# A change to a kernel

A Trainium2 kernel in raw Bass. Each change is traced through the code before it is run; then its result is given, and at the end why.

## The inputs

From the reference program:

~~~python
kernel_name = 'mk_decoder_postln_d1_seqx_r8_cbb2b7'
~~~

The reference program's inputs, by name, type and shape:

~~~text
x: float32 [32, 128, 128]
ctx_1024: float32 [32, 128, 128]
mask_Bx1xSxS2_bk1: bool [32, 1, 128, 128]
L0_attn_w_in: float32 [812, 128]
L0_attn_w_out: float32 [128, 256]
L0_attn_dt_bias: float32 [4]
L0_attn_D: float32 [4]
L0_xattn_Wq: float32 [128, 128]
L0_xattn_bq: float32 [128]
L0_xattn_Wk: float32 [128, 128]
L0_xattn_bk: float32 [128]
L0_xattn_Wv: float32 [128, 128]
L0_xattn_bv: float32 [128]
L0_xattn_Wo: float32 [128, 128]
L0_xattn_bo: float32 [128]
L0_ffn_gate_w: float32 [16, 128]
L0_ffn_gate_bias: float32 [16]
L0_ffn_Wg: float32 [16, 64, 128]
L0_ffn_Wu: float32 [16, 64, 128]
L0_ffn_Wd: float32 [16, 128, 64]
L0_ffn_Ws_g: float32 [128, 128]
L0_ffn_Ws_u: float32 [128, 128]
L0_ffn_Ws_d: float32 [128, 128]
~~~

## The kernel

This version passes the check below. Parts that the changes do not touch are left out, as marked.

~~~python
from contextlib import ExitStack
import concourse.bass as bass
from concourse import mybir
F32 = mybir.dt.float32
F32R = mybir.dt.float32r
BF16 = mybir.dt.bfloat16
U8 = mybir.dt.uint8
ALU = mybir.AluOpType
ACT = mybir.ActivationFunctionType
AX_X = mybir.AxisListType.X
P = 128
NSEQ = 32
GS = 4
NG = NSEQ // GS
GT = GS * P
D_INNER = 256
HEADS = 4
HD = D_INNER // HEADS
ROT = 32
PLAIN = P - ROT
# ... lines 21 to 28 left out
XD = P // XH
# ... lines 30 to 39 left out
class Sem:
    def __init__(self, ctx, nc, name, n=1, by=1):
        self.sem = ctx.enter_context(nc.semaphore(name))
# ... lines 43 to 45 left out
    def at(self, g, k=0):
        return (g * self.n + (2 * self.n + k + 1)) * self.by
class DmaSem:
    def __init__(self, ctx, nc, name, dmas=1):
        self.sem = [ctx.enter_context(nc.semaphore(f"{name}{k}")) for k in range(2)]
# ... lines 51 to 54 left out
    def at(self, g, par):
        return g * (self.step // 2) + self.step * (4 - par) // 2
# ... lines 57 to 68 left out
def bc(ap, shape):
    return ap.to_broadcast(shape)
def residual_dve(dve, g, bank, other, normed, done, passed, res, stats, mv, times=1.0):
    residual_sum(dve, g, bank, other, normed, done, res, times)
    statistics(dve, g, done, passed, res, stats, mv)
def residual_sum(dve, g, bank, other, normed, done, res, times=1.0):
# ... lines 75 to 77 left out
def statistics(dve, g, done, passed, res, stats, mv):
    dve.wait_ge(done.sem, done.at(g, 0))
    for b in range(GS):
        dve.bn_stats(stats[:, b, :], res[:, b, :]).then_inc(done.sem, 1)
    dve.wait_ge(done.sem, done.at(g, GS))
    dve.sem_inc(passed, 1)
    for b in range(GS):
        dve.bn_aggr(mv[:, b, :], stats[:, b, :]).then_inc(done.sem, 1)
def normalise_pool(pool, g, res_ready, done, res, mv, rstd, norm_c, out, out_free=None):
    pool.wait_ge(res_ready.sem, res_ready.at(g, 2 * GS))
    pool.tensor_tensor(rstd[:, :], mv[:, :, 1], norm_c[:, 0, :], ALU.add).then_inc(done.sem, 1)
    pool.tensor_tensor(res[:, :, :], res[:, :, :], bc(mv[:, :, 0:1], [P, GS, P]), ALU.subtract).then_inc(done.sem, 1)
# ... lines 90 to 94 left out
    pool.tensor_tensor(out, res[:, :, :], bc(rstd[:, :, None], [P, GS, P]), ALU.mult).then_inc(done.sem, 1)
# ... lines 96 to 100 left out
def projection_tensors(ctx, nc, t):
    def sb(name, shape, dt=F32):
        return ctx.enter_context(nc.sbuf_tensor(name, shape, dt))
    def sem(name, n=1):
        return Sem(ctx, nc, name, n)
# ... lines 106 to 112 left out
    a.dram = [nc.dram_tensor(n, (2, 2, KEPT, P, 2 * P), BF16, kind="Internal").ap() for n in ("q_scratch", "k_scratch")]
    a.first = sb("q_stack0", [P, 2, XH // 2, 2 * P], BF16), sb("k_stack0", [P, 2, XH // 2, 2 * P], BF16)
    a.ones = ctx.enter_context(nc.semaphore("k_stack0_ones"))
# ... lines 116 to 119 left out
    a.mm = sem("q_mm"), sem("k_mm")
# ... lines 121 to 128 left out
def x1T_hi(act, a, g, bank):
    act.wait_ge(a.p_x.sem, a.p_x.at(g))
    act.wait_ge(a.mm[0].sem, a.mm[0].at(g - 1))
    act.activation(a.xT_hl[:, 0, :], bank[:, :], ACT.Copy).then_inc(a.a_x.sem, 1)
# ... lines 133 to 135 left out
def x1T_lo(dve, a, g, bank):
    dve.wait_ge(a.a_x.sem, a.a_x.at(g))
    dve.tensor_tensor(a.xT_hl[:, 1, :], bank[:, :], a.xT_hl[:, 0, :].bitcast(F32), ALU.subtract).then_inc(a.v_x.sem, 1)
def part_first(act, a, g, par, which, bank):
    act.wait_ge(a.mm[which].sem, a.mm[which].at(g))
    act.wait_ge(a.stored[which].sem[1 - par], a.stored[which].at(g - 1, 1 - par))
    act.activation(a.part[which][:, 0, :], bank[:, :], ACT.Identity, bias=a.bqk[:, which:which + 1]).then_inc(a.act[which].sem, 1)
# ... lines 143 to 156 left out
        mm = pe.transpose(bank[:, b * P:(b + 1) * P], src[:, b, :], t["ident32"][:, :])
# ... lines 158 to 162 left out
        mm = pe.matmul(bank[:, :], a.wqk_hl[:, which, w, :], src[:, v, :], start=(n == 0), stop=(n == 2))
    mm.then_inc(a.mm[which].sem, 1)
def store_parts(sp, a, g, par, which):
# ... lines 166 to 168 left out
    part, rows, done = a.part[which], a.dram[which][par], a.stored[which].sem[par]
    first = 1 - which
    for half in range(2):
        tok = slice(half * 2 * P, half * 2 * P + 2 * P)
        sp.dma_start(rows[half, first:first + 3].rearrange("r p t -> p r t"), part[:, :, tok]).then_inc(done, 16)
    sp.dma_start(rows[:, 3 * which].rearrange("h p t -> p h t"), part[:, 0, :].rearrange("p (h t) -> p h t", h=2)).then_inc(done, 16)
def stack(sp, a, par, half, which, tile):
    rows = a.dram[which][par, half].rearrange("r (e j c) t -> j r e (c t)", e=XD, j=2)
# ... lines 177 to 182 left out
def mixer_output(pe, t, g, bank):
    pe.wait_ge(t["y_gated"].sem, t["y_gated"].at(g, 1))
    pe.wait_ge(t["x1_res"].sem, t["x1_res"].at(g - 1, 0))
    for b in range(GS):
        for k in range(2):
            mm = pe.matmul(bank[:, b * P:(b + 1) * P], t["y"][:, k, b * P:(b + 1) * P], t["w_out"][:, k, :],
                           start=(k == 0), stop=(k == 1))
    mm.then_inc(t["out_mm"].sem, 1)
def mixer(nc, t, d, psum, a):
    with ExitStack() as ctx:
        def sb(name, shape, dt=F32):
            return ctx.enter_context(nc.sbuf_tensor(name, shape, dt))
        def sem(name, n=1, by=1):
            return Sem(ctx, nc, name, n, by)
        ident, ident32, norm_c = t["ident"], t["ident32"], t["norm_c"]
        xT = t["x2"]
# ... lines 199 to 205 left out
        soft = sb("soft", [P, NSEQ, 2 * HEADS])
        gate = sb("gate", [P, NSEQ, HEADS])
        ngate = sb("ngate", [P, NSEQ, HEADS])
        shares = sb("shares", [P, NSEQ, 2, HEADS])
        gamma, beta = shares[:, :, 0, :], shares[:, :, 1, :]
        decay = sb("decay", [P, NSEQ, HEADS])
        alpha = sb("alpha", [P, NSEQ, HEADS])
        upto_s = sb("neg_sums", [P, NSEQ, HEADS])
        sum_rows = sb("sum_rows", [P, P])
        half_dt = sb("half_dt", [P, NSEQ, HEADS])
        th = sb("th", [P, NSEQ, ROT])
        w_loaded, const = sem("w_loaded", 1, 16), sem("const")
        wprep = sem("wprep")
        expo = sb("expo", [P, 2, HEADS, P])
        xhl = sb("xhl", [P, 2, 2, GS, P + 1], F32R)
        turns = sb("turns", [P, GS, HEADS, 2, ROT])
        ang, frac = sb("ang", [P, 2, GT]), sb("frac", [P, 2, GT])
        trig = sb("trig", [P, 2, GT])
        whole = trig
        s_hi, s_lo = sem("x_hi"), sem("x_lo")
        s_coef, s_share, s_alpha = (ctx.enter_context(nc.semaphore(n)) for n in ("exponents_pool", "shares_pool", "alpha_ready"))
        s_turns, s_theta, s_ang = sem("turns_ready", 2), sem("theta_mm", 2), sem("ang_ready", 2)
        s_whole, s_frac, s_trig = sem("whole_ready", 2), sem("frac_ready", 2), sem("trig_ready", 2)
        s_feat = sem("feat_mm", 6)
        s_hiz = sem("feat_act", 4)
        s_prod = sem("feat_dve", 8)
        s_row = [sem(f"row_loaded{b}", 1, 16) for b in range(GS)]
        s_sel = sem("row_causal", GS)
        s_sums, s_summed = (ctx.enter_context(nc.semaphore(n)) for n in ("sums_mm", "sums_copied"))
        s_stored = ctx.enter_context(nc.semaphore("rows_stored"))
        pool_passed = ctx.enter_context(nc.semaphore("mixer_pool_passed"))
# ... lines 237 to 259 stand in the diff
                act.wait_ge(s_frac.sem, s_frac.at(g, k))
                act.wait_ge(s_prod.sem, s_prod.at(g - 1, 3))
                act.activation(trig[:, k, :], frac[:, k, :], ACT.Sin, scale=TWO_PI).then_inc(s_trig.sem, 1)
        def split_hi(act, g, par):
            act.wait_ge(s_y.sem, s_y.at(g - 2, 3))
            act.sem_inc(act_passed, 1)
            act.activation(xhl[:, par, 0, :, 1:], xT[:, bass.ds(g * GS, GS), :], ACT.Copy).then_inc(s_hi.sem, 1)
        def steps_of(pool, g):
            pool.wait_ge(s_theta.sem, s_theta.at(g - 1, 1))
            for cs in range(2):
                pool.tensor_tensor(turns[:, :, :, cs, :],
                                   bc(th[:, bass.ds(g * GS, GS), None, :], [P, GS, HEADS, ROT]),
                                   bc(half_dt[:, bass.ds(g * GS, GS), :, None], [P, GS, HEADS, ROT]),
                                   ALU.mult).then_inc(s_turns.sem, 1)
        def fractions(dve, g):
            dve.wait_ge(s_ang.sem, s_ang.at(g, 1))
            dve.wait_ge(s_prod.sem, s_prod.at(g - 1, 3))
            dve.tensor_scalar(whole[:, :, :], ang[:, :, :], ROUND, -ROUND, ALU.add, ALU.add).then_inc(s_whole.sem, 2)
            dve.wait_ge(s_whole.sem, s_whole.at(g, 1))
            dve.wait_ge(s_trig.sem, s_trig.at(g - 1, 1))
            dve.tensor_tensor(frac[:, :, :], ang[:, :, :], whole[:, :, :], ALU.subtract).then_inc(s_frac.sem, 2)
        def split_lo(dve, g, par):
            dve.wait_ge(s_hi.sem, s_hi.at(g))
# ... lines 283 to 292 stand in the diff
                                   upto[:, :], start=True, stop=True)
# ... lines 294 to 300 stand in the diff
                m = (P, P, PLAIN, PLAIN, P, P)[c]
                w = w_feat[:, :, c, 0:m] if c < 4 else w_z[:, :, (c - 4) * P:(c - 3) * P]
                for n, (i, v) in enumerate(((0, 0), (0, 1), (1, 0))):
                    mm = pe.matmul(bank[0:m, :], w[:, i, :], xhl[:, par, v, :, 1:], start=(n == 0), stop=(n == 2))
                mm.then_inc(s_feat.sem, 1)
        def exponents(pool, half):
            dec = decay[:, HALVES[half], :]
            pool.tensor_tensor(dec, dec, soft[:, HALVES[half], 0:4], ALU.mult).then_inc(s_coef, 1)
        def coefficients(pool, half):
            seqs, dt = HALVES[half], soft[:, HALVES[half], 0:4]
            pool.tensor_tensor(gamma[:, seqs, :], gate[:, seqs, :], dt, ALU.mult).then_inc(s_share, 1)
            pool.wait_ge(s_share, 3 * half + 1)
            pool.tensor_tensor(ngate[:, seqs, :], dt, gamma[:, seqs, :], ALU.subtract).then_inc(s_share, 1)
        def sums(pe, half, bank):
            dec = decay[:, HALVES[half], :].rearrange("p b h -> p (b h)")
            pe.wait_ge(s_coef, half + 1)
            pe.matmul(bank[64 * half:64 * half + 64, 0:P], dec, upto[:, :], start=True, stop=True)
            pe.matmul(bank[:, P:P + 64], upto[:, :], dec, start=True, stop=True).then_inc(s_sums, 1)
        def sums_out(act, half, bank):
            rows_of = slice(64 * half, 64 * half + 64)
            act.wait_ge(s_sums, half + 1)
            act.activation(sum_rows[rows_of, :], bank[rows_of, 0:P], ACT.Copy).then_inc(s_summed, 1)
            act.activation(upto_s[:, HALVES[half], :].rearrange("p b h -> p (b h)"), bank[:, P:P + 64], ACT.Copy, scale=-1.0)\
                .then_inc(s_summed, 1)
        def store_sums(sp, half):
            rows_of = slice(64 * half, 64 * half + 64)
            sp.wait_ge(s_summed, 2 * half + 1)
            sp.dma_start(rows_dram[rows_of, :], sum_rows[rows_of, :]).then_inc(s_stored, 16)
        def load_row(sp, g, b):
            sp.wait_ge(s_exp.sem, s_exp.at(g - 1, HEADS * b + HEADS - 1))
            sp.dma_start(rows[:, b, :, :], rows_dram[bass.ds((g * GS + b) * HEADS, HEADS), :]
                         .rearrange("h t -> (h t)").partition_broadcast(P).rearrange("p (h t) -> p h t", h=HEADS))\
                .then_inc(s_row[b].sem, 16)
        def causal(pool, g, b):
            pool.wait_ge(s_row[b].sem, s_row[b].at(g))
            pool.sem_inc(pool_passed, 1)
            pool.affine_select(out=rows[:, b, :, :], in_=rows[:, b, :, :], compare_op=ALU.is_ge, fill=NEG, base=0,
                               pattern=[[0, HEADS], [1, P]], channel_multiplier=-1).then_inc(s_sel.sem, 1)
        def expos(act, g, b):
            act.wait_ge(s_sel.sem, s_sel.at(g, b))
            act.wait_ge(s_mix.sem, s_mix.at(g, b - 2))
            for h in range(HEADS):
                act.activation(expo[:, b % 2, h, :], rows[:, b, h, :], ACT.Exp,
# ... lines 344 to 347 left out
        def betas(pool, half):
# ... lines 349 to 351 left out
            pool.tensor_tensor(beta[:, seqs, :], ngate[:, seqs, :], alpha[:, seqs, :], ALU.mult).then_inc(s_share, 1)
        with ExitStack() as c1:
# ... lines 354 to 358 left out
            small = c1.enter_context(nc.sbuf_tensor("small", [P, NSEQ, SMALL], F32))
            e8 = c1.enter_context(nc.sbuf_tensor("e8", [P, NSEQ, 2 * HEADS], F32))
            s8 = c1.enter_context(nc.sbuf_tensor("s8", [P, NSEQ, 2 * HEADS], F32))
            q8 = c1.enter_context(nc.sbuf_tensor("q8", [P, NSEQ, 2 * HEADS], F32))
            p8 = c1.enter_context(nc.sbuf_tensor("p8", [P, NSEQ, 2 * HEADS], F32))
            wqk = c1.enter_context(nc.sbuf_tensor("wqk", [P, 2, P], F32))
            s_att = c1.enter_context(nc.semaphore("att_weights"))
            BIASED, DONE = (18, 36), (35, 53)
            s_xt = [c1.enter_context(nc.semaphore(f"xt_loaded{g}")) for g in range(NG)]
            s_mm = c1.enter_context(nc.semaphore("small_mm"))
            s_ev = c1.enter_context(nc.semaphore("small_copied"))
            s_act = c1.enter_context(nc.semaphore("small_act"))
            s_dve = c1.enter_context(nc.semaphore("small_dve"))
            s_pool = c1.enter_context(nc.semaphore("mixer_consts"))
            s_wl = c1.enter_context(nc.semaphore("mixer_weights"))
            s_win = c1.enter_context(nc.semaphore("w_in_loaded"))
            block = c1.enter_context(nc.Block())
            @block.sync
            def _(sp):
                sp.dma_start(w_in[:, :], d["w_inT"]).then_inc(s_win, 16)
                for g in range(NG):
                    sp.dma_start(xT[:, g * GS:(g + 1) * GS, :], d["xT"][:, g * GT:(g + 1) * GT]
# ... lines 381 to 386 left out
                sp.dma_start(a.cin[:, :, :], d["ctxT"][:, 0:2 * GT].rearrange("p (g t) -> p g t", t=GT)).then_inc(s_att, 16)
# ... lines 388 to 396 left out
            def _(pool):
# ... lines 398 to 404 left out
                pool.affine_select(out=upto[:, :], in_=scratch[:, :], compare_op=ALU.is_ge, fill=0.0, base=0,
                                   pattern=[[1, P]], channel_multiplier=-1).then_inc(s_pool, 1)
                pool.affine_select(out=ident[:, :], in_=scratch[:, :], compare_op=ALU.is_equal, fill=0.0, base=0,
                                   pattern=[[1, P]], channel_multiplier=-1).then_inc(s_pool, 1)
                pool.affine_select(out=ident32[:, :], in_=scratch[:, :], compare_op=ALU.is_equal, fill=0.0, base=0,
# ... lines 410 to 416 stand in the diff
                coefficients(pool, 0)
                betas(pool, 0)
                pool.wait_ge(s_dve, DONE[1])
                exponents(pool, 1)
            @block.tensor
            def _(pe):
                for s in (s_theta, s_feat, s_xx, s_g, s_y, s_o):
                    s.prime(pe)
                pe.wait_ge(s_win, 16)
                for g in range(NG):
# ... lines 427 to 429 left out
                    for b in range(GS):
                        mm = pe.matmul(psum[g % 2][:, b * SMALL:(b + 1) * SMALL], xT[:, g * GS + b, :],
                                       w_in[:, O_S:], start=True, stop=True)
                    mm.then_inc(s_mm, 1)
# ... lines 434 to 440 stand in the diff
            @block.scalar
            def _(act):
                for s in (s_hi, s_hiz, s_exp, s_ang, s_trig):
                    s.prime(act)
                act.wait_ge(s_xt[0], 16)
                split_hi(act, 0, 0)
                for half, seqs in enumerate(HALVES):
                    for g in range(half * NG // 2, (half + 1) * NG // 2):
                        act.wait_ge(s_mm, g + 1)
                        act.activation(small[:, g * GS:(g + 1) * GS, :], psum[g % 2][:, 0:GS * SMALL], ACT.Copy).then_inc(s_ev, 1)
# ... lines 451 to 457 left out
                sums_out(act, 0, PX0)
# ... lines 459 to 461 left out
                sums_out(act, 1, PX1)
            @block.vector
            def _(dve):
# ... lines 465 to 469 left out
                for s in (s_lo, s_prod, s_xg, s_mix, s_yg, s_whole, s_frac):
# ... lines 471 to 479 left out
                link(dve.tensor_tensor(w_dx32[:, :].rearrange("p (h e) -> p h e", h=HEADS),
                                       w_in[:, O_X:O_X + D_INNER].rearrange("p (h e) -> p h e", h=HEADS),
                                       bc(d_skip[:, :, None], [P, HEADS, HD]), ALU.mult))
                parts = [(w_feat[:, :, c, :].rearrange("p v (h r) -> p v h r", h=4), bc(w_in[:, None, o:o + ROT], [P, 4, ROT]))
                         for c, o in ((0, O_B), (1, O_C))]
                parts += [(w_feat[:, :, c, 0:PLAIN], w_in[:, o + ROT:o + P]) for c, o in ((2, O_B), (3, O_C))]
# ... lines 486 to 497 left out
                for half, seqs in enumerate(HALVES):
# ... lines 499 to 510 left out
                    link(dve.tensor_scalar(q, p, 1.0 / 13, None, ALU.mult))
                    for k in range(5, 0, -1):
                        link(dve.scalar_tensor_tensor(q, q, 1.0 / (2 * k + 1), p, ALU.add, ALU.mult))
                    link(dve.scalar_tensor_tensor(q, q, 1.0, s, ALU.add, ALU.mult))
                    link(dve.tensor_scalar(p, u, 0.0, None, ALU.max))
                    link(dve.scalar_tensor_tensor(u, q, 2.0, p, ALU.mult, ALU.add))
                    link(dve.tensor_scalar(half_dt[:, seqs, :], soft[:, seqs, 0:4], 0.5, None, ALU.mult))
                    link(dve.tensor_scalar(decay[:, seqs, :], soft[:, seqs, 4:8], -1.0, -A_FLOOR, ALU.mult, ALU.min))
                    assert steps[0] == DONE[half], steps
                fractions(dve, 0)
        xres = sb("xres0", [P, GS, P]), t["xres1"]
        b_rot = sb("b_rot", [P, 2, 2, GT])
        plain = sb("plain", [PLAIN, 2, 2, 2, GT], F32R)
        tz = sb("tz", [P, 2, 2, GT])
        mix = sb("mix", [P, 2, HEADS, P])
# ... lines 526 to 528 left out
        res, stats, mv, rstd = t["res"], t["stats"], t["mv"], t["rstd"]
        x1 = t["x1"]
        s_res, s_x1 = t["x1_res"], t["x1_out"]
        block = ctx.enter_context(nc.Block())
        @block.sync
        def _(sp):
# ... lines 535 to 537 left out
            for g in range(2):
                sp.dma_start(a.mask8[:, g, :].bitcast(mybir.dt.int32), d["mask"][:, g * GT:(g + 1) * GT])\
                    .then_inc(a.d_mask.sem[g], 16)
            sp.wait_ge(s_stored, 32)
            def group(g, par, left):
                sp.wait_ge(s_res.sem, s_res.at(g - 2, 0))
                sp.dma_start(xres[par][:, :, :], d["x"].rearrange("(b t) d -> t b d", t=P)[:, bass.ds(g * GS, GS), :])\
# ... lines 545 to 556 left out
            pairs(sp, group)
        @block.scalar
        def _(act):
            for s in (a.a_c, a.a_x, *a.act):
                s.prime(act)
# ... lines 562 to 568 stand in the diff
                    act.wait_ge(s_feat.sem, s_feat.at(g, 4 + k))
                    act.wait_ge(s_yg.sem, s_yg.at(g - 1, k))
                    act.activation(tz[:, 0, k, :], (P0, P1)[k][:, :], ACT.Tanh, scale=0.5).then_inc(s_hiz.sem, 1)
            def group(g, par, left):
                if left:
                    split_hi(act, g + 1, 1 - par)
                for b in range(GS):
# ... lines 576 to 581 left out
                    if not left and b == 0:
                        x1T_hi(act, a, 0, P0)
                        part_first(act, a, 0, 0, 1, P1)
                    if not left and b == 1:
                        part_second(act, a, 0, 1)
                        context_hi(act, a, 1, 1)
                        part_first(act, a, 0, 0, 0, P0)
                    if not left and b == 2:
                        part_second(act, a, 0, 0)
                        part_first(act, a, 1, 1, 1, P1)
                    if not left and b == 3:
                        part_second(act, a, 1, 1)
                        x1T_hi(act, a, 1, P0)
# ... lines 595 to 608 left out
        def _(pool):
            for s in (s_x1, *a.third):
# ... lines 611 to 615 left out
            def normalise(g):
                normalise_pool(pool, g, s_res, s_x1, res, mv, rstd, norm_c, x1[:, bass.ds(g * GS, GS), :])
            def group(g, par, left):
# ... lines 619 to 627 left out
                if left:
# ... lines 629 to 633 left out
                    if left == 2:
                        pool.wait_ge(s_frac.sem, s_frac.at(g + 2, 1))
# ... lines 636 to 647 left out
            for b in range(2):
                inputs_of(0, b)
            pairs(pool, group)
        @block.vector
        def _(dve):
# ... lines 653 to 667 stand in the diff
                    dve.tensor_tensor(plain[:, par, k, 1, :], (P0, P1)[k][0:PLAIN, :], plain[:, par, k, 0, :].bitcast(F32),
                                      ALU.subtract).then_inc(s_prod.sem, 1)
            def gates(g):
                for k in range(2):
                    dve.wait_ge(s_hiz.sem, s_hiz.at(g, 2 + k))
                    dve.wait_ge(s_yg.sem, s_yg.at(g - 1, k))
                    dve.scalar_tensor_tensor(tz[:, 1, k, :], tz[:, 0, k, :], 1.0, (P0, P1)[k][:, :], ALU.add, ALU.mult)\
                        .then_inc(s_prod.sem, 1)
            def inputs_of(g, b):
                dve.wait_ge(s_xx.sem, s_xx.at(g, b))
                dve.wait_ge(s_w.sem, s_w.at(g, b - 2))
                dve.tensor_tensor(xg[:, b % 2, :, :].rearrange("p s (h e) -> p (s h) e", h=HEADS),
                                  (PX0, PX1)[b % 2][:, :].rearrange("p (s h e) -> p (s h) e", s=2, h=HEADS),
                                  bc(shares[:, bass.ds(g * GS + b, 1), :, :].rearrange("p o s h -> p (o s h)")[:, :, None],
                                     [P, 2 * HEADS, HD]), ALU.mult).then_inc(s_xg.sem, 1)
            def group(g, par, left):
                if left:
                    split_lo(dve, g + 1, 1 - par)
# ... lines 686 to 696 stand in the diff
                        x1T_lo(dve, a, 0, P0)
                        part_rest(dve, a, 0, 1, P1)
                    if not left and b == 1:
                        context_lo(dve, a, 1, 1)
                        part_rest(dve, a, 0, 0, P0)
                    if not left and b == 3:
                        part_rest(dve, a, 1, 1, P1)
                        x1T_lo(dve, a, 1, P0)
# ... lines 705 to 710 left out
                dve.wait_ge(s_prod.sem, s_prod.at(g, 7))
                for k in range(2):
                    dve.scalar_tensor_tensor(y[:, k, :], tz[:, 1, k, :], 0.5, (PY0, PY1)[k][:, :], ALU.mult, ALU.mult)\
                        .then_inc(s_yg.sem, 1)
                if left:
                    gates(g + 1)
                    inputs_of(g + 1, 0)
                    if left == 1:
# ... lines 719 to 726 stand in the diff
            dve.wait_ge(s_share, 6)
            inputs_of(0, 0)
            pairs(dve, group)
        @block.tensor
        def _(pe):
            for s in (a.p_x, *a.mm):
                s.prime(pe)
            def tokens(g, par, b):
                bank = (PX0, PX1)[b % 2]
                pe.wait_ge(s_xg.sem, s_xg.at(g, b - 2))
                for shift in range(2):
                    for n, (a, v) in enumerate(((0, 0), (0, 1), (1, 0))):
                        mm = pe.matmul(bank[:, shift * D_INNER:(shift + 1) * D_INNER], xhl[:, par, a, b, 1 - shift:P + 1 - shift],
# ... lines 740 to 754 stand in the diff
            def skip(g, par):
                for k in range(2):
                    pe.wait_ge(s_yg.sem, s_yg.at(g - 1, k))
                    for n, (a, v) in enumerate(((0, 0), (0, 1), (1, 0))):
                        pe.matmul((PY0, PY1)[k][:, :], w_dx[:, a, k * P:(k + 1) * P], xhl[:, par, v, :, 1:],
                                  start=(n == 0), stop=False, skip_group_check=True)
            def back(g, b):
                pe.wait_ge(s_mix.sem, s_mix.at(g, b))
                pe.wait_ge(s_w.sem, s_w.at(g, b))
                for h in range(HEADS):
                    mm = pe.matmul((PY0, PY1)[h // 2][64 * (h % 2):64 * (h % 2) + 64, b * P:(b + 1) * P],
                                   w_tok[:, b % 2, h * HD:(h + 1) * HD], mix[:, b % 2, h, :],
                                   start=False, stop=True, skip_group_check=True)
                mm.then_inc(s_y.sem, 1)
            def group(g, par, left):
                if left:
                    theta(pe, g + 1)
                skip(g, par)
# ... lines 773 to 784 stand in the diff
                        project(pe, a, 0, 0, P0)
                    if not left and b == 2:
                        pe.wait_ge(a.dve[1].sem, a.dve[1].at(0))
                        project(pe, a, 1, 1, P1)
                if not left:
                    pe.wait_ge(a.dve[0].sem, a.dve[0].at(0))
                    transpose_x1(pe, a, t, x1[:, GS:2 * GS, :], P0)
# ... lines 792 to 794 left out
                if left:
                    tokens(g + 1, 1 - par, 0)
                if not left:
                    pe.wait_ge(a.dve[1].sem, a.dve[1].at(1))
# ... lines 799 to 805 stand in the diff
            pairs(pe, group)
def attention(nc, t, d, psum, a, e):
    NROW = NP * XD
    UNITS = 4
    DIAG = P + XD
    with ExitStack() as ctx:
        def sb(name, shape, dt=F32):
            return ctx.enter_context(nc.sbuf_tensor(name, shape, dt))
        def sem(name, n=1, by=1):
            return Sem(ctx, nc, name, n, by)
        def raw(name):
            return ctx.enter_context(nc.semaphore(name))
# ... lines 818 to 829 left out
        nmT = sb("nmT", [48, GT], BF16)
# ... lines 831 to 834 left out
        res, stats, mv, rstd = t["res"], t["stats"], t["mv"], t["rstd"]
        x1, x2, ident, ident32, norm_c = (t[k] for k in ("x1", "x2", "ident", "ident32", "norm_c"))
# ... lines 837 to 853 left out
        sp_passed, act_passed, dve_passed, pe_passed = raw("att_sp_passed"), raw("att_act_passed"), raw("att_dve_passed"), raw("att_pe_passed")
        pool_passed = raw("att_pool_passed")
        TT0, TT1, SS0, SS1, U0, U1, PF, PO = psum
# ... lines 857 to 861 left out
        def _(sp):
            def loads(g, par):
                sp.wait_ge(p_v.sem, p_v.at(g - 2))
                sp.dma_start(cin[:, par, :], d["ctxT"][:, bass.ds(g * GT, GT)]).then_inc(d_c.sem[par], 16)
# ... lines 866 to 967 left out
        def _(act):
# ... lines 969 to 976 left out
            def store_max(g, par, half):
                act.wait_ge(p_mt.sem, p_mt.at(g, half))
                act.wait_ge(d_ms[half].sem[1 - par], d_ms[half].at(g - 1, 1 - par))
                tok = slice(half * 2 * P, half * 2 * P + 2 * P)
                act.activation(nmT[:, tok], PO[:, :].bitcast(BF16)[0:48, tok], ACT.Copy).then_inc(a_mt.sem, 1)
# ... lines 982 to 984 left out
                act.dma_start(m_dram[par, half], nmT[:, tok]).then_inc(d_ms[half].sem[par], 16)
# ... lines 986 to 1044 left out
        def _(dve):
# ... lines 1046 to 1086 left out
            def norm(g):
# ... lines 1088 to 1090 left out
                dve.tensor_tensor(flat, flat, U1[:, :], ALU.mult).then_inc(v_norm.sem, 1)
# ... lines 1092 to 1158 left out
        def _(pe):
# ... lines 1160 to 1182 left out
            def masked(banks, par, b, kind):
                for ver in range(2):
                    for j in range(2):
                        rows, half = slice(64 * j, 64 * j + 64), (j + ver) % 2
# ... lines 1187 to 1189 left out
            def products(banks, left_stack, right_stack, k, par, b, p, done):
                half, tok = b // 2, slice(b % 2 * P, b % 2 * P + P)
                for i in range(4):
                    for j in range(2):
                        row, c0 = unit_rows(2 * j + p)
# ... lines 1195 to 1198 left out
            def scores(g, par, b, p):
                pe.wait_ge(v_max.sem, v_max.at(g, 4 * b + 2 * p - 1))
                masked((SS0, SS1), par, b, 2)
                products((SS0, SS1), q_stack, k_stack, NROW, par, b, p, p_s)
# ... lines 1203 to 1214 left out
            def weigh(g, par, b, k):
# ... lines 1216 to 1223 left out
                for i in range(4):
                    for u in range(UNITS):
                        if k:
                            mm = pe.matmul(U1[32 * u:32 * u + 32, 0:P], ones_s[:, 4 * b + i, :, :].rearrange("p r c -> p (r c)"),
                                           prob[:, b % 2, u, i, :], start=(b == 0 and i == 0), stop=(b == GS - 1 and i == 3),
                                           skip_group_check=True)
# ... lines 1230 to 1242 left out
            def max_rows(g, half, freed):
                pe.wait_ge(v_split.sem, v_split.at(g, 4 * half + 3))
                pe.wait_ge(*freed)
# ... lines 1246 to 1326 left out
def expert_tensors(ctx, nc, t, psum, a):
    def sb(name, shape, dt=F32):
        return ctx.enter_context(nc.sbuf_tensor(name, shape, dt))
    def sem(name, n=1):
        return Sem(ctx, nc, name, n)
# ... lines 1332 to 1340 left out
    e.before = sb("before", [P, 4, 4])
# ... lines 1342 to 1354 left out
    e.loaded, e.steps, e.dve_passed = (ctx.enter_context(nc.semaphore(n)) for n in
# ... lines 1356 to 1362 left out
    before, steps = e.before, e.steps
# ... lines 1364 to 1412 left out
def expert_scores(dve, e, g):
    dve.wait_ge(e.a_l.sem, e.a_l.at(g))
    dve.wait_ge(e.v_sel.sem, e.v_sel.at(g - 1, 11))
    dve.tensor_scalar(e.score[:, :, :], e.th16[:, :, :], 0.5, 0.5, ALU.mult, ALU.add).then_inc(e.v_sc.sem, 1)
# ... lines 1417 to 1442 left out
def select_experts(dve, e, g):
# ... lines 1444 to 1450 left out
    dve.sem_inc(e.dve_passed, 1)
# ... lines 1452 to 1455 left out
    dve.sem_inc(e.dve_passed, 1)
# ... lines 1457 to 1475 left out
        mm = pe.transpose(e.PF[:, b * P:(b + 1) * P], src[:, b, :], e.ident32[:, :])
# ... lines 1477 to 1480 left out
        mm = pe.matmul(e.PF[:, b * EXPERTS:(b + 1) * EXPERTS], e.xT32[:, b * P:(b + 1) * P], e.wg_raw[:, :], start=True, stop=True)
# ... lines 1482 to 1486 left out
        mm = pe.transpose(e.PF[0:32, b * P:(b + 1) * P],
                          e.cw_hl[:, b, :, :].rearrange("p v e -> p (v e)").bitcast(F32), e.ident32[:, :])
    mm.then_inc(e.p_c.sem, 1)
def experts(nc, t, d, out, psum, e):
    with ExitStack() as ctx:
        def sb(name, shape, dt=F32):
            return ctx.enter_context(nc.sbuf_tensor(name, shape, dt))
        def sem(name, n=1, by=1):
            return Sem(ctx, nc, name, n, by)
        def raw(name):
            return ctx.enter_context(nc.semaphore(name))
# ... lines 1498 to 1503 left out
        res, stats, mv, rstd = t["res"], t["stats"], t["mv"], t["rstd"]
        normed = sb("normed", [P, 2, GS, P])
        x2, ident32, norm_c = t["x2"], t["ident32"], t["norm_c"]
# ... lines 1507 to 1511 left out
        dve_passed = e.dve_passed
        GG, UU, WW, PF, PO = psum[0:2], psum[2:4], psum[4:6], psum[6], psum[7]
        block = ctx.enter_context(nc.Block())
        @block.sync
        def _(sp):
# ... lines 1517 to 1519 left out
            def load(g, par):
                sp.wait_ge(p_x.sem, p_x.at(g - 2))
                sp.dma_start(xs[:, par, :, :], x2[:, bass.ds(g * GS, GS), :]).then_inc(d_x.sem[par], 16)
# ... lines 1523 to 1565 left out
        def _(dve):
            for s in (v_gu, v_hid, v_res):
                s.prime(dve)
            def hidden(g, par, c):
# ... lines 1570 to 1576 left out
                dve.tensor_tensor(dst, sg[:, k, :], UU[k][:, :], ALU.mult).then_inc(v_gu.sem, 1)
                if c:
                    dve.wait_ge(v_gu.sem, v_gu.at(g, c))
                    dve.wait_ge(p_w.sem, p_w.at(g, c - 1))
                    dve.tensor_tensor(hid[:, c, :], gu[:, k, :], WW[(c - 1) % 2][:, :], ALU.mult).then_inc(v_hid.sem, 1)
# ... lines 1582 to 1605 left out
        def _(pe):
# ... lines 1607 to 1612 left out
            def up(g, par, c):
                k = (par + c) % 2
                for which, bank, freed, done in ((0, GG[k], a_s, p_g), (1, UU[k], v_gu, p_u)):
                    pe.wait_ge(freed.sem, freed.at(g, c - 2))
                    for n, (a, v) in enumerate(((0, 0), (0, 1), (1, 0))):
                        mm = pe.matmul(bank[:, :], w_up[:, which, a, c, :], xT_hl[par][:, v, :], start=(n == 0), stop=(n == 2))
# ... lines 1619 to 1624 left out
            def down(g, c):
# ... lines 1626 to 1630 left out
                for b in range(GS):
                    mm = pe.matmul(PO[:, b * P:(b + 1) * P], hid[:, c, b * P:(b + 1) * P], w_down[:, c, :],
                                   start=(c == 0 and b == 0), stop=(c == NC - 1), skip_group_check=True)
# ... lines 1634 to 1647 left out
                if left:
                    up(*nxt, 1)
                down(g, NC - 1)
            up(0, 0, 0)
            up(0, 0, 1)
# ... lines 1653 to 1660 stand in the diff
            t[name] = ctx.enter_context(nc.sbuf_tensor(name, [P, P], F32))
        a = projection_tensors(ctx, nc, t)
        t["w_out"] = ctx.enter_context(nc.sbuf_tensor("w_out", [P, 2, P], F32))
        t["y"] = ctx.enter_context(nc.sbuf_tensor("y", [P, 2, GT], F32))
        t["xres1"] = ctx.enter_context(nc.sbuf_tensor("xres1", [P, GS, P], F32))
        t["y_gated"], t["out_mm"], t["x_in"] = Sem(ctx, nc, "y_gated", 2), Sem(ctx, nc, "out_mm"), DmaSem(ctx, nc, "x_in")
        for name, shape in (("res", [P, GS, P]), ("stats", [P, GS, 6]), ("mv", [P, GS, 2]), ("rstd", [P, GS])):
            t[name] = ctx.enter_context(nc.sbuf_tensor(name, shape, F32))
        for x in ("x1", "x2"):
            t[x + "_res"], t[x + "_out"] = Sem(ctx, nc, x + "_sum_ready", 1 + 2 * GS), Sem(ctx, nc, x + "_ready", 4)
        t["norm_c"] = ctx.enter_context(nc.sbuf_tensor("norm_c", [P, 2, GS], F32))
        mixer(nc, t, d, psum, a)
        e = expert_tensors(ctx, nc, t, psum, a)
        attention(nc, t, d, psum, a, e)
        experts(nc, t, d, out, psum, e)
# ... lines 1676 to 1682 left out
def lay_out(inputs):
# ... lines 1684 to 1688 left out
    m = np.asarray(a["mask"]).reshape(NSEQ, P, P)
    kinds = (m, np.roll(m, P // 2, 1), m.swapaxes(1, 2), np.roll(m.swapaxes(1, 2), P // 2, 1))
    a["mask"] = np.ascontiguousarray(np.stack(kinds).transpose(2, 1, 0, 3)).reshape(P, NSEQ * KINDS * P).view(np.int32)
# ... lines 1692 to 1699 left out
def kernel(**inputs):
# ... lines 1701 to 1705 left out
    out = nc.dram_tensor("out", (NSEQ * P, P), F32, kind="ExternalOutput").ap()
    build(nc, d, out)
    r = run_bass_kernel_spmd(nc, [{k + "_in": a for k, a in arrays.items()}], core_ids=[0])
    return r.results[0]["out"].reshape(NSEQ, P, P)
~~~

## The check

Each version is built for the chip and then run in the instruction-level simulator with its race detector on. The run must end, and the outputs must be finite and agree with the reference within bounds. A version can fail by a data race, a semaphore race, a deadlock, NaN or inf, wrong values, a read of memory that it has not written, or a refusal by the build. The simulator fills memory that was never written with NaN and refuses most reads of bytes that still belong to an earlier tile.

## Change 1, to the kernel above

~~~diff
--- before.py
+++ after.py
@@ -237,23 +237,23 @@
         rows_dram = nc.dram_tensor("sum_rows_scratch", (NSEQ * HEADS, P), F32, kind="Internal").ap()
         rows = sb("rows", [P, GS, HEADS, P])
         s_xx = sem("x_mm", GS)
-        s_g = sem("g_mm", GS)
+        s_g = sem("g_mm", 2 * GS)
         s_exp = sem("expo_ready", GS * HEADS)
         s_xg, s_w = sem("xg_ready", GS), sem("w_ready", GS)
         s_mix = sem("mix_ready", GS)
         s_y = sem("y_mm", GS)
         s_yg, s_o, s_x = t["y_gated"], t["out_mm"], t["x_in"]
-        c_rot = sb("c_rot", [P, 2, 2, 2, GT])
+        c_rot = sb("c_rot", [P, 2, 2, GT])
         s_zero = ctx.enter_context(nc.semaphore("x_zero_columns"))
-        s_off = ctx.enter_context(nc.semaphore("c_rot_zeroed"))
         act_passed = ctx.enter_context(nc.semaphore("mixer_act_passed"))
         dve_passed = ctx.enter_context(nc.semaphore("mixer_dve_passed"))
-        P0, P1, PX0, PX1, PG, PY0, PY1, PO = psum
+        P0, P1, PX0, PX1, GA, GB, PY0, PY1 = psum
+        pair = t["pair"]
         HALVES = (slice(0, NSEQ // 2), slice(NSEQ // 2, NSEQ))
         def angles(act, g):
-            for k in range(2):
-                act.wait_ge(s_theta.sem, s_theta.at(g, k))
-                act.wait_ge(s_frac.sem, s_frac.at(g - 1, k))
+            for n, k in enumerate((1, 0)):
+                act.wait_ge(s_theta.sem, s_theta.at(g, n))
+                act.wait_ge(s_frac.sem, s_frac.at(g - 1, 1))
                 act.activation(ang[:, k, :], (P0, P1)[k][:, :], ACT.Identity, bias=phase[:, 0:1]).then_inc(s_ang.sem, 1)
         def sines(act, g):
             for k in range(2):
@@ -283,10 +283,12 @@
             dve.tensor_tensor(xhl[:, par, 1, :, 1:], xT[:, bass.ds(g * GS, GS), :], xhl[:, par, 0, :, 1:].bitcast(F32),
                               ALU.subtract)\
                 .then_inc(s_lo.sem, 1)
-        def theta(pe, g):
+        def theta(pe, g, output_in_P0=True):
             pe.wait_ge(s_turns.sem, s_turns.at(g, 1))
-            for k in range(2):
-                pe.wait_ge(s_prod.sem, s_prod.at(g - 1, 6 + k))
+            pe.wait_ge(s_prod.sem, s_prod.at(g - 1, 7))
+            for k in (1, 0):
+                if k == 0 and output_in_P0:
+                    pe.wait_ge(s_res.sem, s_res.at(g - 2, 0))
                 for b in range(GS):
                     mm = pe.matmul((P0, P1)[k][:, b * P:(b + 1) * P],
                                    turns[:, b, 2 * k:2 * k + 2, :, :].rearrange("p h c r -> p (h c r)"),
@@ -294,7 +296,7 @@
                 mm.then_inc(s_theta.sem, 1)
         def features(pe, g, par, cs):
             pe.wait_ge(s_lo.sem, s_lo.at(g))
-            freed = [(s_ang, 0), (s_ang, 1), (s_prod, 1), (s_prod, 3), (s_prod, 4), (s_prod, 5)]
+            freed = [(s_ang, 1), (s_ang, 1), (s_prod, 1), (s_prod, 3), (s_prod, 4), (s_prod, 5)]
             for c in cs:
                 bank = (P0, P1)[c % 2]
                 pe.wait_ge(freed[c][0].sem, freed[c][0].at(g, freed[c][1]))
@@ -410,7 +412,6 @@
                                    pattern=[[1, P]], channel_multiplier=-1).then_inc(s_pool, 1)
                 for k, value in enumerate((LN_EPS, -0.5)):
                     pool.memset(norm_c[:, k, :], value).then_inc(s_pool, 1)
-                pool.memset(c_rot[:, :, :, :, :], 0.0).then_inc(s_off, 1)
                 pool.wait_ge(s_dve, DONE[0])
                 exponents(pool, 0)
                 steps_of(pool, 0)
@@ -434,7 +435,7 @@
                 pe.wait_ge(s_ev, NG)
                 pe.wait_ge(s_pool, 2)
                 sums(pe, 0, PX0)
-                theta(pe, 0)
+                theta(pe, 0, False)
                 pe.wait_ge(s_zero, 1)
                 features(pe, 0, 0, (0, 1))
                 sums(pe, 1, PX1)
@@ -562,7 +563,7 @@
             def plain_hi(g, par):
                 for k in range(2):
                     act.wait_ge(s_feat.sem, s_feat.at(g, 2 + k))
-                    act.wait_ge(s_g.sem, s_g.at(g - 2, GS - 1))
+                    act.wait_ge(s_g.sem, s_g.at(g - 2, 2 * GS - 1))
                     act.activation(plain[:, par, k, 0, :], (P0, P1)[k][0:PLAIN, :], ACT.Copy).then_inc(s_hiz.sem, 1)
             def gates(g):
                 for k in range(2):
@@ -653,15 +654,12 @@
             for s in (s_res, a.v_c, a.v_x, *a.dve):
                 s.prime(dve)
             def rotate(g, par):
-                dve.wait_ge(s_g.sem, s_g.at(g - 2, GS - 1))
+                dve.wait_ge(s_g.sem, s_g.at(g - 2, 2 * GS - 1))
                 dve.wait_ge(s_feat.sem, s_feat.at(g, 0))
                 dve.wait_ge(s_trig.sem, s_trig.at(g, 1))
                 dve.tensor_tensor(b_rot[:, par, :, :], bc(P0[:, None, :], [P, 2, GT]), trig[:, :, :], ALU.mult).then_inc(s_prod.sem, 2)
                 dve.wait_ge(s_feat.sem, s_feat.at(g, 1))
-                for j in range(2):
-                    half = slice(64 * j, 64 * j + 64)
-                    dve.tensor_tensor(c_rot[half, par, :, j, :], bc(P1[half, None, :], [64, 2, GT]), trig[half, :, :], ALU.mult)\
-                        .then_inc(s_prod.sem, 1)
+                dve.tensor_tensor(c_rot[:, par, :, :], bc(P1[:, None, :], [P, 2, GT]), trig[:, :, :], ALU.mult).then_inc(s_prod.sem, 2)
             def plain_lo(g, par):
                 for k in range(2):
                     dve.wait_ge(s_hiz.sem, s_hiz.at(g, k))
@@ -686,11 +684,12 @@
                 for b in range(GS):
                     if b:
                         inputs_of(g, b)
-                    dve.wait_ge(s_g.sem, s_g.at(g, b))
+                    dve.wait_ge(s_g.sem, s_g.at(g, 2 * b + 1))
                     dve.wait_ge(s_exp.sem, s_exp.at(g, HEADS * b + HEADS - 1))
                     dve.wait_ge(s_y.sem, s_y.at(g, b - 2))
-                    dve.tensor_tensor(mix[:, b % 2, :, :], PG[:, :].rearrange("p (h t) -> p h t", h=HEADS),
-                                      expo[:, b % 2, :, :], ALU.mult).then_inc(s_mix.sem, 1)
+                    dve.tensor_tensor(mix[:, b % 2, :, :].rearrange("p (k j) t -> p j k t", j=2),
+                                      pair[:, :, b % 2 * 2 * P:(b % 2 + 1) * 2 * P].rearrange("p j (k t) -> p j k t", k=2),
+                                      expo[:, b % 2, :, :].rearrange("p (k j) t -> p j k t", j=2), ALU.mult).then_inc(s_mix.sem, 1)
                     if left and b == 0:
                         fractions(dve, g + 1)
                     if not left and b == 0:
@@ -719,8 +718,7 @@
                         context_lo(dve, a, 0, 0)
                     dve.wait_ge(s_o.sem, s_o.at(g))
                     dve.wait_ge(s_x.sem[par], s_x.at(g, par))
-                    residual_dve(dve, g, PO, xres[par][:, :, :], s_x1, s_res, dve_passed, res, stats, mv)
-            dve.wait_ge(s_off, 1)
+                    residual_dve(dve, g, P0, xres[par][:, :, :], s_x1, s_res, dve_passed, res, stats, mv)
             rotate(0, 0)
             plain_lo(0, 0)
             gates(0)
@@ -740,15 +738,19 @@
                                        w_x[:, v, :], start=(n == 0), stop=(n == 2))
                 mm.then_inc(s_xx.sem, 1)
             def scores(g, par, b):
-                pe.wait_ge(s_mix.sem, s_mix.at(g, b - 1))
-                tok = slice(b * P, (b + 1) * P)
+                pe.wait_ge(s_mix.sem, s_mix.at(g, b - 2))
+                tok, c0 = slice(b * P, (b + 1) * P), b % 2 * 2 * P
                 for n, (a, v) in enumerate(((0, 0), (0, 1), (1, 0))):
-                    pe.matmul(PG[:, :], plain[:, par, 0, a, tok], bc(plain[:, par, 1, v, None, tok], [PLAIN, HEADS, P]),
-                              start=(n == 0), stop=False, skip_group_check=True)
+                    for bank in (GA, GB):
+                        pe.matmul(bank[:, c0:c0 + 2 * P], plain[:, par, 0, a, tok], bc(plain[:, par, 1, v, None, tok], [PLAIN, 2, P]),
+                                  start=(n == 0), stop=False, skip_group_check=True)
                 for k in range(2):
-                    mm = pe.matmul(PG[:, 2 * k * P:(2 * k + 2) * P], b_rot[:, par, k, tok], c_rot[:, par, k, :, tok],
-                                   start=False, stop=True, skip_group_check=True)
-                mm.then_inc(s_g.sem, 1)
+                    for j, bank in enumerate((GA, GB)):
+                        rows = slice(64 * j, 64 * j + 64)
+                        mm = pe.matmul(bank[:, c0 + k * P:c0 + (k + 1) * P], b_rot[rows, par, k, tok], c_rot[rows, par, k, tok],
+                                       start=False, stop=True, skip_group_check=True)
+                        if k:
+                            mm.then_inc(s_g.sem, 1)
             def first_scores(g, par):
                 pe.wait_ge(s_prod.sem, s_prod.at(g, 5))
                 scores(g, par, 0)
@@ -773,12 +775,13 @@
                 if not left:
                     pe.wait_ge(s_prod.sem, s_prod.at(g, 7))
                     pe.wait_ge(s_x1.sem, s_x1.at(0, 3))
+                    pe.wait_ge(s_res.sem, s_res.at(g - 1, 0))
                     transpose_x1(pe, a, t, x1[:, 0:GS, :], P0)
                     project(pe, a, 0, 1, P1)
                 for b in range(1, GS):
                     tokens(g, par, b)
+                    scores(g, par, b)
                     back(g, b - 1)
-                    scores(g, par, b)
                     if left and b < 3:
                         features(pe, g + 1, 1 - par, (2 * b - 2, 2 * b - 1))
                     if not left and b == 1:
@@ -799,7 +802,8 @@
                     project(pe, a, 1, 0, P1)
                 if left:
                     first_scores(g + 1, 1 - par)
-                    mixer_output(pe, t, g, PO)
+                    pe.wait_ge(s_prod.sem, s_prod.at(g + 1, 6))
+                    mixer_output(pe, t, g, P0)
             features(pe, 0, 0, range(2, 6))
             tokens(0, 0, 0)
             first_scores(0, 0)
@@ -1653,8 +1657,13 @@
             pairs(pe, group)
 def build(nc, d, out):
     with ExitStack() as ctx:
-        psum = [ctx.enter_context(nc.psum_tensor(f"bank{k}", [P, 512], F32)) for k in range(8)]
-        t = {k: ctx.enter_context(nc.sbuf_tensor(k, [P, NSEQ, P], F32)) for k in ("x1", "x2")}
+        t = {}
+        low = [ctx.enter_context(nc.psum_tensor(f"bank{k}", [P, 512], F32)) for k in range(4)]
+        t["pair"] = ctx.enter_context(nc.psum_tensor("bank_pair", [P, 2, 512], F32))
+        psum = [*low, *(t["pair"][:, j, :] for j in range(2)),
+                *(ctx.enter_context(nc.psum_tensor(f"bank{k}", [P, 512], F32)) for k in range(6, 8))]
+        for k in ("x1", "x2"):
+            t[k] = ctx.enter_context(nc.sbuf_tensor(k, [P, NSEQ, P], F32))
         t["ident"] = ctx.enter_context(nc.sbuf_tensor("ident", [P, P], BF16))
         t["ident32"] = ctx.enter_context(nc.sbuf_tensor("ident32", [P, P], F32))
         for name in ("w_v", "w_o", "b_v", "b_o"):
~~~

### Trace

1. The hunks, in order:
 - `s_g` gets `2 * GS` counts per group. `c_rot` loses its `j` axis. `s_off` is gone. The banks become `P0, P1, PX0, PX1, GA, GB, PY0, PY1`, and `PO` goes. `pair` is the view over GA and GB.
 - `angles` visits k = 1, then 0, and waits on `s_frac` at count 1.
 - `theta` waits for `s_prod` 7, writes P1 first, then P0 after `s_res.at(g - 2, 0)`.
 - `features`: `freed[0]` is now `(s_ang, 1)`.
 - The pool memset of `c_rot` goes. The first theta gets `False`.
 - `plain_hi` and `rotate` wait at `2 * GS - 1`. `rotate` has one c_rot write with +2.
 - `mix` reads two banks through `pair`. The residual reads P0.
 - `scores` alternates column halves, waits for `s_mix` at b - 2, and uses 64-row matmuls.
 - PE group: a new `s_res` wait, scores before back, an `s_prod` 6 wait, output to P0.
 - `build`: four banks, the pair tensor, two more banks.

2. `s_g` counts. `Sem.at(g, k)` is g·n + 2n + k + 1. With n = 8, each `scores` call increments on k = 1 for j = 0 and j = 1, so 2 per call and 8 per group. Mix b = 0 at g = 0 waits for 16 + 2 = 18, b = 1 for 20, b = 3 for 24. `plain_hi` at g = 2 waits for group 0's count 24. The last matmul of each call meets the wait, and matmuls complete in program order. The counts agree.

3. Removed zeros: is anything read that was zeroed before? The old matmul used all 128 rows of b_rot against c_rot with zeros in the opposite half. The new one reads `b_rot[rows, ...]` and `c_rot[rows, ...]` with rows 0:64 or 64:128. `rotate` writes all 128 rows of `c_rot[:, par, :, :]` before `first_scores` passes `s_prod.at(g, 5)`. No zeros are needed, and both uses of `s_off` are removed together.

4. `s_prod` counts: rotate adds 2 + 2, plain_lo 2, gates 2, so 8 per group as n = 8 declares. Gates k = 0 has index 6, k = 1 index 7. This matches.

5. Head order. GA holds j = 0 and GB j = 1; within each, the k column blocks of 128. Mix views `pair` as p j k t and mix/expo as `(k j)`, so head 2k + j meets bank j, block k. theta lays out `(h c r)` with 64 rows per head, which matches j. Values agree, and each operand has three free dims.

6. Accumulate bits. `start=(n == 0)` on 256 columns of GA clears bits over the whole 2 KiB bank, as the Trainium skill's page "PSUM — Partial Sum Buffer" states. The other half's group is finished in program order before this, and only bits are cleared, so its data stays. The n = 1, 2 and row-half matmuls then accumulate where bits were set. Row half 0 writes GA only and row half 64 writes GB only, so two row tiles do not share a bank. That closes.

7. P0 reuse. At the end of group g, PE waits for `s_prod.at(g + 1, 6)`, the last read of P0 by gates(g + 1), before `mixer_output` overwrites P0. In group g + 1, theta(g + 2) writes P1 after `s_prod.at(g + 1, 7)` and P0 after `s_res.at(g, 0)`, which follows the residual's read. At g = 0, theta(1) asks for `s_res.at(-1, 0)`, that is -9 + 18 + 1 = 10, below the 18 that `at` implies a prime leaves. In the last group the transpose into P0 waits for `s_res.at(g - 1, 0)`. Reads and writes are ordered.

8. Angles. PE's first theta increment is P1, and ACT waits `s_theta.at(g, 0)` with k = 1. The second is P0. Features c = 0 and c = 1 both wait for `s_ang` at 1, after both reads.

9. Could the new waits form a cycle? DVE runs y(g), then gates(g + 1), then inputs_of(g + 1, 0). PE issues tokens(g + 1, 0) and first_scores before waiting on `s_prod` 6. gates needs the features c = 4, 5 of g + 1, whose call is in a left-out line. theta's `s_res.at(g - 1, 0)` depends on the output matmul of g - 1, issued earlier. scores(b) needs mix(b - 2), which needs scores(b - 2) and back(b - 4). No cycle shows.

10. Column halves inside one bank: can PE write GA while DVE reads GA? Take g = 0. `first_scores` runs scores(0, 0) with c0 = 0, columns 0:256 of GA and GB. `s_g` reaches 18, and DVE may start mix b = 0, which reads `pair[:, :, 0:256]`, both banks, all 128 partitions. PE goes through skip and tokens(0, 1), whose wait is `s_xg.at(g, -1)`, a count of an earlier group. Then scores(0, 1) waits for `s_mix.at(g, -1)`, also earlier, and writes columns 256:512 of GA and GB.

11. Does anything else put scores(0, 1) after mix(0)? skip waits on `s_yg.at(-1, k)`. theta waits on turns, `s_prod`, `s_res`, none of them this mix. Mix(0) also waits for exponents from ACT, so it may start late, right when PE writes. A middle trip: scores(g, 2) waits for mix(g, 0) while mix(g, 1) reads columns 256:512; tokens(g, 2) waits only for `s_xg.at(g, 0)`, issued before mix(g, 0). back(g, 1), which does wait for mix(g, 1), now stands after scores(g, 2). At the boundary, scores(g + 1, 0) waits for mix(g, 2) while mix(g, 3) may be reading. Nothing orders any of these pairs.

12. The byte ranges are disjoint, but the banks and quadrants are the same. The Trainium skill's PSUM page says that a TensorE write and a VectorE read on one bank × 32-partition quadrant at once raise a collision, disjoint columns included, and that guarding must be by bank. The former code waited for `s_mix` at b - 1 over the single bank PG and so kept the two apart.

13. Space: c_rot shrinks by 4 KiB per partition and PSUM is 4 + 2 + 2 = 8 banks. The pair's two rows of 512 fp32 each fill one bank. No build refusal shows.

14. Weighing. Counts, head order, P0 handover and accumulate bits hold. The half-bank double buffer leaves matmul writes and vector reads of GA and GB unordered in every group. The forecast is a PSUM bank conflict, met at the first scores/mix pair; what doubt there is concerns whether the detector judges by bank or by byte.

Verdict before the run: it fails with a data race (chance of passing: 34 in 100).

### Result

The version failed with a data race.

~~~text
PsumBankConflict: PSUM bank conflict (core 0): PE WRITE(bank_pair) and the earlier DVE READ(bank_pair) both use PSUM bank 4, partitions 0-31, and nothing orders them: the earlier instruction is DVE instruction #71 and engine PE is only synchronized with DVE instructions through #68.
Prior Instruction I-1505 : DVE TensorTensor wait:S[y_mm]>=R[DVE_tmp_1502] out=[dt.float32@mix_set:[[1024, 128], [128, 2], [256, 2], [1, 128]]] in=[dt.float32@bank_pair_set:[[1024, 128], [512, 2], [1, 256]], dt.float32@expo_set:[[1024, 128], [128, 2], [256, 2], [1, 128]]] op=AluOpType.mult  update:S[mix_ready]++1
Current Instruction I-2056 :  PE Matmult wait:S[mix_ready]>=R[PE_tmp_2046] out=[dt.float32@bank_pair_set+256:[[1024, 128], [1, 256]]] in=[dt.float32r@plain_set+1152:[[4096, 96], [0, 2], [1, 128]], dt.float32r@plain_set+128:[[4096, 96], [1, 128]]] start_tensor_calc=True stop_tensor_calc=False tile_size=(128, 128) tile_position=(0, 0) 
~~~

## Why change 1 failed

Another version passed the same check. Against the failing version:

~~~diff
--- before.py
+++ after.py
@@ -688,7 +688,7 @@
                     dve.wait_ge(s_exp.sem, s_exp.at(g, HEADS * b + HEADS - 1))
                     dve.wait_ge(s_y.sem, s_y.at(g, b - 2))
                     dve.tensor_tensor(mix[:, b % 2, :, :].rearrange("p (k j) t -> p j k t", j=2),
-                                      pair[:, :, b % 2 * 2 * P:(b % 2 + 1) * 2 * P].rearrange("p j (k t) -> p j k t", k=2),
+                                      pair[:, :, 0:2 * P].rearrange("p j (k t) -> p j k t", k=2),
                                       expo[:, b % 2, :, :].rearrange("p (k j) t -> p j k t", j=2), ALU.mult).then_inc(s_mix.sem, 1)
                     if left and b == 0:
                         fractions(dve, g + 1)
@@ -738,16 +738,16 @@
                                        w_x[:, v, :], start=(n == 0), stop=(n == 2))
                 mm.then_inc(s_xx.sem, 1)
             def scores(g, par, b):
-                pe.wait_ge(s_mix.sem, s_mix.at(g, b - 2))
-                tok, c0 = slice(b * P, (b + 1) * P), b % 2 * 2 * P
+                pe.wait_ge(s_mix.sem, s_mix.at(g, b - 1))
+                tok = slice(b * P, (b + 1) * P)
                 for n, (a, v) in enumerate(((0, 0), (0, 1), (1, 0))):
                     for bank in (GA, GB):
-                        pe.matmul(bank[:, c0:c0 + 2 * P], plain[:, par, 0, a, tok], bc(plain[:, par, 1, v, None, tok], [PLAIN, 2, P]),
+                        pe.matmul(bank[:, 0:2 * P], plain[:, par, 0, a, tok], bc(plain[:, par, 1, v, None, tok], [PLAIN, 2, P]),
                                   start=(n == 0), stop=False, skip_group_check=True)
                 for k in range(2):
                     for j, bank in enumerate((GA, GB)):
                         rows = slice(64 * j, 64 * j + 64)
-                        mm = pe.matmul(bank[:, c0 + k * P:c0 + (k + 1) * P], b_rot[rows, par, k, tok], c_rot[rows, par, k, tok],
+                        mm = pe.matmul(bank[:, k * P:(k + 1) * P], b_rot[rows, par, k, tok], c_rot[rows, par, k, tok],
                                        start=False, stop=True, skip_group_check=True)
                         if k:
                             mm.then_inc(s_g.sem, 1)
~~~

`scores` waits only for `s_mix.at(g, b - 2)`, while consecutive `b` use opposite column halves of the same two banks, GA and GB.

The message's write starts at `bank_pair_set+256` with `start_tensor_calc=True`. Its offsets `plain_set+128` and `+1152` mean b = 1, par 0: the first GA matmul of `scores`, likely in group 0. The read, I-1505, takes columns 0:256 of both banks, so it is the `mix` of an even `b`, likely b = 0. With n = 4, `s_mix.at(g, -1)` is the previous group's last count, so that wait does not cover this read; the message has PE synchronized with DVE only through #68, while the read is #71. `back(g, b - 1)`, which waits for that mix, now stands after `scores`.

The deciding rule is the Trainium skill's, on the page "PSUM — Partial Sum Buffer", and the message agrees: a TensorE write and a VectorE read must be ordered per bank and quadrant, even at disjoint columns.

In the repair, `s_mix.at(g, b - 1)` makes each write wait for the previous read, which cures the conflict. The fixed `0:2 * P` columns only drop the second half, now pointless.

The original kernel had the `b - 1` wait on PG. By that page an actual overlap on a chip raises `PSUM_COLLISION`, and the colliding read mostly returns wrong data; not run there.

The trace in hindsight. The forecast was right. Steps 10 to 12 decided it: the half-bank pair scores(0, 1) against mix(0), and the per-bank rule.

Step 13 is false: "c_rot shrinks by 4 KiB per partition". It goes from 2·2·2·512·4 = 16384 bytes to 8192, so by 8 KiB; the verdict is unaffected.

Step 11's "Nothing orders any of these pairs" is unproven for scores(g + 1, 0) against mix(g, 3). `back(g, 3)` and the calls behind `s_prod.at(g + 1, 5)` are in left-out lines. The same holds for step 9's features 4 and 5, and for the issue of `s_turns`.

The result settles step 14's doubt: the detector judges by bank, here bank 4, partitions 0-31, not by byte.

To carry over. When a change double-buffers PSUM by column halves and loosens a wait from `b - 1` to `b - 2`, check whether both halves lie in the same bank and quadrants. If they do, the matmul writes still have to wait for the vector engine's previous read.
